# A change to a kernel

A Trainium2 kernel in Tile for eight cores. Each change is traced through the code before it is run; then its result is given, and at the end why.

## The inputs

From the reference program:

~~~python
kernel_name = 'mk_cond_resid_d2_seqx_r4_da0455'
~~~

The reference program's inputs, by name, type and shape, before any split over the cores:

~~~text
x: bfloat16 [2, 1024, 256]
cond_1024: bfloat16 [2, 256]
L0_cond_Wx: bfloat16 [256, 1024]
L0_cond_Wh: bfloat16 [256, 1024]
L0_cond_b: bfloat16 [1024]
L1_cond_W_router: bfloat16 [8, 512]
L1_cond_router_bias: bfloat16 [8]
L1_cond_s_w1: bfloat16 [2, 512, 256]
L1_cond_s_w3: bfloat16 [2, 512, 256]
L1_cond_s_w2: bfloat16 [2, 256, 512]
L1_cond_r_w1: bfloat16 [8, 256, 256]
L1_cond_r_w2: bfloat16 [8, 256, 256]
~~~

## The kernel

This version passes the check below.

~~~python
import concourse.bass as bass
from concourse import mybir
from concourse.masks import make_identity
AF = mybir.ActivationFunctionType
OP = mybir.AluOpType
F32 = mybir.dt.float32
BF = mybir.dt.bfloat16
K = 7
LOW = 5
W = 24
NBS = (76, 76, 64, 64)
STARTS = (0, 76, 152, 216)
NBLK = 4
NT = 280
NEG = -29952.0
ALL = ("core_a", "core_b", "hbm")
GROUP = [list(range(8))]
def input_shard_spec():
    return {
        "L1_cond_r_w1": (ALL, None, None),
        "L1_cond_r_w2": (ALL, None, None),
        "L1_cond_s_w1": ("core_a", ("core_b", "hbm"), None),
        "L1_cond_s_w3": ("core_a", ("core_b", "hbm"), None),
        "L1_cond_s_w2": ("core_a", None, ("core_b", "hbm")),
    }
def kernel(tc, ins, outs):
    nc = tc.nc
    out = outs[0][:, :, :]
    ins = {k: v[tuple(slice(None) for _ in v.shape)] for k, v in ins.items()}
    x = ins["x"].flatten_outer_dims()
    cond = ins["cond_1024"]
    ET = mybir.EngineType
    spid = nc.sync.partition_id()
    own = nc.s_assert_within(spid * 256, 0, 1792, skip_runtime_bounds_check_because="rank is 0 to 7")
    with (
        tc.sbuf_pool(name="sb", bufs=1) as sb,
        tc.psum_pool(name="ps", bufs=1) as pp,
    ):
        def bank(i, dt=F32):
            return pp.tile([128, 512 if dt == F32 else 1024], dt, name=f"bank{i}", tag=f"p{i}")
        xs = sb.tile([128, 2, 256], BF, name="xs")
        xs2 = sb.tile([W, 256], BF, name="xs2")
        wx = sb.tile([128, 2, 1024], BF, name="wx")
        wh = sb.tile([128, 2, 1024], BF, name="wh")
        cT = sb.tile([128, 2], BF, name="cT")
        wxv = ins["L0_cond_Wx"].rearrange("(k p) m -> p k m", p=128)
        whv = ins["L0_cond_Wh"].rearrange("(k p) m -> p k m", p=128)
        dum = sb.tile([1, 1], F32, name="dum")
        nc.gpsimd.memset(dum[:], 0.0)
        c2 = sb.tile([128, 2, 2], BF, name="c2")
        with tc.manual_schedule(engines={ET.Activation}):
            nc.scalar.dma_start(out=wx[:, :, 0:512], in_=wxv[:, :, 0:512])
            with nc.allow_non_contiguous_dma(reason="512 elements"):
                nc.scalar.dma_start(out=c2[:].rearrange("p b k -> p (b k)"), in_=cond.flatten().rearrange("(j p) -> p j", p=128))
            nc.scalar.activation(out=dum[:], in_=dum[:], func=AF.Sigmoid)
        warm = sb.tile([128, 512], BF, name="warm")
        nc.vector.memset(warm[:], 0.0)
        bw = sb.tile([128, 1024], BF, name="bw")
        nc.vector.memset(bw[:], 0.0)
        nc.vector.memset(bw[32:33, 256:512], NEG)
        nc.vector.memset(bw[64:65, 512:768], NEG)
        nc.scalar.dma_start(out=bw[0:1, :], in_=ins["L0_cond_b"][None, :])
        nc.scalar.dma_start(out=wx[:, :, 512:1024], in_=wxv[:, :, 512:1024])
        nc.sync.dma_start(out=xs[:], in_=x[bass.ds(own, 256), :].rearrange("(t p) d -> p t d", p=128))
        off = ((spid % 4 + 3) // 4) * W
        row0 = nc.s_assert_within(spid * 256 - off, 0, 1792, skip_runtime_bounds_check_because="rank is 0 to 7")
        nc.sync.dma_start(out=xs2[:], in_=x[bass.ds(row0, W), :])
        nc.sync.dma_start(out=wh[:], in_=whv)
        vpid = nc.vector.partition_id()
        rw1 = sb.tile([128, 2, 256], BF, name="rw1")
        rw2 = sb.tile([128, 2, 256], BF, name="rw2")
        sw1 = sb.tile([128, 256], BF, name="sw1")
        sw3 = sb.tile([128, 256], BF, name="sw3")
        sw2 = sb.tile([128, 2, 128], BF, name="sw2")
        nc.sync.dma_start(out=rw1[:], in_=ins["L1_cond_r_w1"].rearrange("o (k p) d -> p (o k) d", p=128))
        nc.sync.dma_start(out=rw2[:], in_=ins["L1_cond_r_w2"].rearrange("o (k p) d -> p (o k) d", p=128))
        nc.sync.dma_start(out=sw1[:], in_=ins["L1_cond_s_w1"].flatten_outer_dims())
        nc.sync.dma_start(out=sw3[:], in_=ins["L1_cond_s_w3"].flatten_outer_dims())
        nc.sync.dma_start(out=sw2[:], in_=ins["L1_cond_s_w2"].rearrange("o (k p) h -> p (o k) h", p=128))
        wr = sb.tile([8, 512], BF, name="wr")
        nc.sync.dma_start(out=wr[:], in_=ins["L1_cond_W_router"])
        rb = sb.tile([128, 8], BF, name="rb")
        nc.sync.dma_start(out=rb[:], in_=ins["L1_cond_router_bias"].partition_broadcast(128))
        ident = sb.tile([128, 128], BF, name="ident")
        make_identity(nc, ident[:])
        pw0 = bank(7)
        for _ in range(8):
            nc.tensor.matmul(pw0[:], lhsT=warm[:, 0:128], rhs=warm[:], start=True, stop=True)
        first8 = sb.tile([128, 8], F32, name="first8")
        nc.vector.memset(first8[:], 0.0)
        nc.vector.memset(first8[:, 0:1], 1.0)
        nc.vector.memset(first8[:, 4:5], 1.0)
        rr = [sb.tile([128, 96], BF, name=f"rr{i}") for i in range(2)]
        for i in range(2):
            nc.vector.memset(rr[i][:], 0.0)
            nc.vector.memset(rr[i][0:1, :], 1.0)
        nc.vector.tensor_copy(out=rr[0][32:33, W:W + 1], in_=first8[32:33, bass.ds(vpid, 1)])
        nc.vector.tensor_copy(out=rr[0][64:65, W - 1:W], in_=first8[64:65, bass.ds(vpid, 1)])
        h0T = sb.tile([128, 2], BF, name="h0T")
        order = {ET.PE, ET.Activation, ET.DVE}
        xT = sb.tile([128, 2, NT], BF, name="xT")
        with tc.manual_schedule(engines=order):
            for k in range(2):
                pX = bank(6 + k, BF)
                ks = slice(k * 128, (k + 1) * 128)
                for t in range(2):
                    nc.tensor.transpose(pX[:, W + t * 128:W + (t + 1) * 128], xs[:, t, ks], ident[:])
                nc.tensor.transpose(pX[:, 0:W], xs2[:, ks], ident[:W, :W])
                if k == 0:
                    nc.vector.tensor_copy(out=xT[:, k, :], in_=pX[:, 0:NT])
                else:
                    nc.scalar.copy(out=xT[:, k, :], in_=pX[:, 0:NT])
            nc.vector.tensor_copy(out=cT[:].rearrange("p (o k) -> p o k", o=1), in_=c2[:, bass.ds(vpid // 4, 1), :])
            nc.vector.tensor_scalar(out=h0T[:], in0=cT[:], scalar1=first8[:, bass.ds(vpid, 1)], scalar2=None, op0=OP.mult)
        mine = sb.tile([128, 14 * 128], BF, name="mine")
        every = sb.tile([128, 8, 14 * 128], BF, name="every")
        wrT = sb.tile([128, 4, 8], BF, name="wrT")
        wrF = sb.tile([128, 2, 8], F32, name="wrF")
        blocks = []
        for k in range(2):
            for j in range(2):
                blocks.append(rw1[:, j, k * 128:(k + 1) * 128])
        for k in range(2):
            for j in range(2):
                blocks.append(rw2[:, j, k * 128:(k + 1) * 128])
        for src in (sw1, sw3):
            for k in range(2):
                blocks.append(src[:, k * 128:(k + 1) * 128])
        for j in range(2):
            blocks.append(sw2[:, j, :])
        def prep(g):
            if g == 4:
                pR = bank(6, BF)
                for k in range(4):
                    nc.tensor.transpose(pR[:, k * 8:(k + 1) * 8], wr[:, k * 128:(k + 1) * 128], ident[:8, :8])
                nc.vector.tensor_copy(out=wrT[:].rearrange("p a b -> p (a b)"), in_=pR[:, 0:32])
                nc.vector.tensor_copy(out=wrF[:].rearrange("p a b -> p (a b)"), in_=pR[:, 0:16])
                with tc.collective(replica_groups=GROUP, shared_outs=[every[:]], sems=1) as cc:
                    (recv,) = cc.sems
                    inc = cc.remote_dma_broadcast_einops(every[:], mine[:], remote_sem=recv, repeat="R p f -> S p R f")
                    cc.wait_inc(recv, inc, acquire=[every[:]])
                return
            pW = bank(7 - g % 2, BF)
            lo, hi = (0, 4, 8, 11)[g], (4, 8, 11, 14)[g]
            for j in range(lo, hi):
                nc.tensor.transpose(pW[:, (j - lo) * 128:(j - lo + 1) * 128], blocks[j], ident[:])
            nc.vector.tensor_copy(out=mine[:, lo * 128:hi * 128], in_=pW[:, 0:(hi - lo) * 128])
        pb_ = [bank(b) for b in range(6)]
        def chunk(b, m):
            if m < 6:
                return pb_[b], m * NBS[b]
            return pb_[4 + b // 2], (b % 2) * 2 * NBS[0] + (m - 6) * NBS[b]
        def opens(b, m):
            return m == 0 or (m == 6 and b in (0, 2))
        hl = [sb.tile([128, 2, NT], BF, name=f"hl{i}") for i in range(2)]
        hb = [sb.tile([128, 2, NT], F32, name=f"hb{i}") for i in range(2)]
        db = [sb.tile([128, 2, NT + 1], BF, name=f"db{i}") for i in range(2)]
        for d in db:
            nc.vector.memset(d[:, :, 0:1], 0.0)
        tl = {}
        for nm, w, lead in (("gi", 2, 0), ("gg", 2, 0), ("fo", 4, 1), ("uu", 2, 1), ("tch", 2, 0)):
            for b in range(NBLK):
                for dt in (BF, F32):
                    tl[nm, b, dt] = sb.tile([128, w, NBS[b] + lead], dt, name=f"{nm}{b}{'l' if dt == BF else 'f'}")
        cb = [sb.tile([128, 2, NBS[b] + 1], F32, name=f"cb{b}") for b in range(NBLK)]
        for dt in (BF, F32):
            for b in range(NBLK):
                nc.gpsimd.memset(tl["fo", b, dt][:, 0:2, 0:1], 0.0)
            nc.gpsimd.memset(tl["uu", 0, dt][:, :, 0:1], 0.0)
        def hist(it):
            return hl[it % 2] if it <= LOW else hb[it % 2]
        def front(it, b):
            c0, n = STARTS[b], NBS[b]
            dt = BF if it <= LOW else F32
            gi, gg, fo, uu = (tl[nm, b, dt] for nm in ("gi", "gg", "fo", "uu"))
            chs = (6, 7, 0, 1, 2, 3, 4, 5) if it > 1 or b else (0, 1, 2, 3, 6, 7, 4, 5)
            if it == 2 and b == 0:
                for m in chs:
                    pt, p0 = chunk(b, m)
                    for k in range(2):
                        nc.tensor.matmul(pt[:, p0 + W:p0 + W + 1], lhsT=wh[:, k, m * 128:(m + 1) * 128], rhs=h0T[:, k:k + 1], start=False, stop=False, skip_group_check=True)
            for m in chs:
                pt, p0 = chunk(b, m)
                o_ap = pt[:, p0:p0 + n]
                ms = slice(m * 128, (m + 1) * 128)
                if it == 1:
                    for k in range(2):
                        nc.tensor.matmul(o_ap, lhsT=wx[:, k, ms], rhs=xT[:, k, c0:c0 + n], start=(k == 0 and opens(b, m)), stop=False, skip_group_check=True)
                    nc.tensor.matmul(o_ap, lhsT=bw[:, ms], rhs=rr[min(b, 1)][:, 0:n], start=False, stop=False, skip_group_check=True)
                else:
                    d = db[(it - 1) % 2]
                    for k in range(2):
                        nc.tensor.matmul(o_ap, lhsT=wh[:, k, ms], rhs=d[:, k, c0:c0 + n], start=False, stop=(it == K and k == 1), skip_group_check=True)
            pg, p0 = chunk(b, 6)
            nc.scalar.activation(out=gg[:], in_=pg[:, p0:p0 + 2 * n].rearrange("p (a n) -> p a n", a=2), func=AF.Tanh)
            nc.scalar.activation(out=gi[:], in_=pb_[b][:, 0:2 * n].rearrange("p (a n) -> p a n", a=2), func=AF.Sigmoid)
            nc.scalar.activation(out=fo[:, :, 1:], in_=pb_[b][:, 2 * n:6 * n].rearrange("p (a n) -> p a n", a=4), func=AF.Sigmoid)
        def update(it, b):
            n = NBS[b]
            dt = BF if it <= LOW else F32
            gi, gg, fo, uu = (tl[nm, b, dt] for nm in ("gi", "gg", "fo", "uu"))
            nc.vector.tensor_tensor(out=uu[:, :, 1:], in0=gi[:], in1=gg[:], op=OP.mult)
            if b > 0:
                nc.gpsimd.tensor_copy(out=uu[:, :, 0:1], in_=cb[b - 1][:, :, NBS[b - 1]:NBS[b - 1] + 1])
        def scan(it, b):
            dt = BF if it <= LOW else F32
            fo, uu = tl["fo", b, dt], tl["uu", b, dt]
            nc.vector.tensor_tensor_scan(out=cb[b][:].rearrange("p a n -> p (a n)"), data0=fo[:, 0:2, :].rearrange("p a n -> p (a n)"), data1=uu[:].rearrange("p a n -> p (a n)"), initial=0.0, op0=OP.mult, op1=OP.add)
        x2 = sb.tile([128, 2, 256], BF, name="x2")
        x2f = sb.tile([128, 2, 256], F32, name="x2f")
        def back_act(it, b):
            nc.scalar.activation(out=tl["tch", b, BF if it <= LOW else F32][:], in_=cb[b][:, :, 1:], func=AF.Tanh)
        def hidden(it, b):
            c0, n = STARTS[b], NBS[b]
            dt = BF if it <= LOW else F32
            fo, tch = tl["fo", b, dt], tl["tch", b, dt]
            h = hist(it)[:, :, c0:c0 + n]
            if it == 1:
                dn = db[it % 2][:, :, c0 + 1:c0 + n + 1]
                nc.vector.tensor_tensor(out=dn, in0=fo[:, 2:4, 1:], in1=tch[:], op=OP.mult)
                nc.gpsimd.tensor_copy(out=h, in_=dn)
            else:
                nc.vector.tensor_tensor(out=h, in0=fo[:, 2:4, 1:], in1=tch[:], op=OP.mult)
        def delta(it, b):
            c0, n = STARTS[b], NBS[b]
            h = hist(it)[:, :, c0:c0 + n]
            if it == 1:
                return
            if it < K:
                (nc.gpsimd if it == K - 1 else nc.vector).tensor_tensor(out=db[it % 2][:, :, c0 + 1:c0 + n + 1], in0=h, in1=hist(it - 1)[:, :, c0:c0 + n], op=OP.subtract)
            else:
                lo = max(c0, W)
                src = (xT[:, :, lo:c0 + n], hist(it)[:, :, lo:c0 + n])
                (nc.vector if b > 1 else nc.gpsimd).tensor_tensor(out=x2[:, :, lo - W:c0 + n - W], in0=src[0], in1=src[1], op=OP.add)
                nc.gpsimd.tensor_tensor(out=x2f[:, :, lo - W:c0 + n - W], in0=src[0], in1=src[1], op=OP.add)
        slots = [(it, b) for it in range(1, K + 1) for b in range(NBLK)]
        iota = sb.tile([128, 8], F32, name="iota")
        for e in range(8):
            nc.gpsimd.memset(iota[:, e:e + 1], float(e))
        iota_b = iota[:].rearrange("p (o e) -> p o e", o=1).to_broadcast([128, 2, 8])
        s = sb.tile([128, 2, 8], F32, name="s")
        th = sb.tile([128, 2, 8], F32, name="th")
        gates = sb.tile([128, 2, 8], F32, name="gates")
        hall = sb.tile([128, 2, 8, 128], BF, name="hall")
        fin = [sb.tile([128, 256], BF, name=f"fin{t}") for t in range(2)]
        allf = [sb.tile([128, 8, 256], BF, name=f"allf{t}") for t in range(2)]
        nb = [0]
        def rot():
            b_ = (0, 1, 6, 7, 2, 3)[nb[0] % 6]
            nb[0] += 1
            return bank(b_)
        def first_layer(dst, t, srcs):
            for q, pair in enumerate(srcs):
                for k in range(2):
                    nc.tensor.matmul(dst[:, q * 128:(q + 1) * 128], lhsT=pair[k], rhs=x2[:, k, t * 128:(t + 1) * 128], start=(q == 0 and k == 0), stop=(k == 1), skip_group_check=True)
        sh = {}
        def shared(t, g):
            pa, pb = rot(), rot()
            first_layer(pa, t, [[every[:, r, (8 + k) * 128:(9 + k) * 128] for k in range(2)] for r in range(4 * g, 4 * g + 4)])
            first_layer(pb, t, [[every[:, r, (10 + k) * 128:(11 + k) * 128] for k in range(2)] for r in range(4 * g, 4 * g + 4)])
            sl = sb.tile([128, 512], F32, name=f"sl{t}{g}")
            t1 = sb.tile([128, 512], F32, name=f"t1{t}{g}")
            nc.scalar.activation(out=sl[:], in_=pa[:], func=AF.Sigmoid)
            nc.vector.scalar_tensor_tensor(out=t1[:], in0=pa[:], scalar=0.125, in1=sl[:], op0=OP.mult, op1=OP.mult)
            sh[t, g] = pb, t1
        def glu(t, g):
            pb, t1 = sh[t, g]
            nc.vector.tensor_tensor(out=hall[:, t, 4 * g:4 * g + 4, :].rearrange("p a n -> p (a n)"), in0=pb[:], in1=t1[:], op=OP.mult)
        def router(t):
            ts = slice(t * 128, (t + 1) * 128)
            o_ap = pr[:, t * 8:(t + 1) * 8]
            for k in range(2):
                nc.tensor.matmul(o_ap, lhsT=cT[:, k:k + 1].to_broadcast([128, 128]), rhs=wrT[:, 2 + k, :], start=(t == 0 and k == 0), stop=False, skip_group_check=True)
            for k in range(2):
                nc.tensor.matmul(o_ap, lhsT=x2f[:, k, ts], rhs=wrF[:, k, :], start=False, stop=(k == 1), skip_group_check=True)
        def gate():
            nc.scalar.activation(out=s[:].rearrange("p a b -> p (a b)"), in_=pr[:, 0:16], func=AF.Sigmoid)
            sel = sb.tile([128, 2, 8], F32, name="sel")
            nc.vector.tensor_tensor(out=sel[:], in0=s[:], in1=rb[:].rearrange("p (o e) -> p o e", o=1).to_broadcast([128, 2, 8]), op=OP.add)
            mx = sb.tile([128, 2, 8], F32, name="mx")
            ix = sb.tile([128, 2, 8], mybir.dt.uint32, name="ix")
            for t in range(2):
                nc.vector.max(out=mx[:, t, :], in_=sel[:, t, :])
            for t in range(2):
                nc.vector.max_index(out=ix[:, t, :], in_max=mx[:, t, :], in_values=sel[:, t, :])
            ixf = sb.tile([128, 2, 2], F32, name="ixf")
            nc.vector.tensor_copy(out=ixf[:], in_=ix[:, :, 0:2])
            m0 = sb.tile([128, 2, 8], F32, name="m0")
            m1 = sb.tile([128, 2, 8], F32, name="m1")
            g = nc.gpsimd
            nc.vector.tensor_tensor(out=m0[:], in0=iota_b, in1=ixf[:, :, 0:1].to_broadcast([128, 2, 8]), op=OP.is_equal)
            nc.vector.tensor_tensor(out=m1[:], in0=iota_b, in1=ixf[:, :, 1:2].to_broadcast([128, 2, 8]), op=OP.is_equal)
            g.tensor_tensor(out=m0[:], in0=m0[:], in1=m1[:], op=OP.add)
            g.tensor_tensor(out=s[:], in0=s[:], in1=m0[:], op=OP.mult)
            d4 = sb.tile([128, 2, 4], F32, name="d4")
            d2 = sb.tile([128, 2, 2], F32, name="d2")
            den = sb.tile([128, 2, 1], F32, name="den")
            g.tensor_tensor(out=d4[:], in0=s[:, :, 0:4], in1=s[:, :, 4:8], op=OP.add)
            g.tensor_tensor(out=d2[:], in0=d4[:, :, 0:2], in1=d4[:, :, 2:4], op=OP.add)
            g.tensor_tensor(out=den[:], in0=d2[:, :, 0:1], in1=d2[:, :, 1:2], op=OP.add)
            r = sb.tile([128, 2, 1], F32, name="r")
            g.tensor_scalar(out=r[:], in0=den[:], scalar1=1e-9, scalar2=None, op0=OP.add)
            ok = sb.tile([128, 2, 1], F32, name="ok")
            g.tensor_scalar(out=ok[:], in0=den[:], scalar1=1e-9, scalar2=0.25, op0=OP.is_gt, op1=OP.mult)
            half = sb.tile([128, 2, 1], F32, name="half")
            g.tensor_scalar(out=half[:], in0=ok[:], scalar1=-0.5, scalar2=0.125, op0=OP.mult, op1=OP.add)
            g.tensor_tensor(out=m0[:], in0=m0[:], in1=half[:].to_broadcast([128, 2, 8]), op=OP.mult)
            return m0, r, ok
        def gate2(m0, r, ok):
            g = nc.gpsimd
            ri = sb.tile([128, 2, 1], F32, name="ri")
            nc.vector.reciprocal(out=ri[:], in_=r[:])
            g.tensor_tensor(out=r[:], in0=ri[:], in1=ok[:], op=OP.mult)
            g.tensor_tensor(out=s[:], in0=s[:], in1=r[:].to_broadcast([128, 2, 8]), op=OP.mult)
            g.tensor_tensor(out=gates[:], in0=s[:], in1=m0[:], op=OP.add)
        ges = {}
        def routed(t, g):
            ph = rot()
            first_layer(ph, t, [[every[:, e, k * 256 + j * 128:k * 256 + (j + 1) * 128] for k in range(2)] for e in (2 * g, 2 * g + 1) for j in range(2)])
            ge = sb.tile([128, 2, 2, 128], BF, name=f"ge{t}{g}")
            nc.scalar.activation(out=ge[:].rearrange("p e j n -> p (e j n)"), in_=ph[:], func=AF.Gelu)
            ges[t, g] = ge
        def base(t):
            o_ap = po[:, t * 256:(t + 1) * 256]
            for k in range(2):
                nc.tensor.matmul(o_ap[:, k * 128:(k + 1) * 128], lhsT=x2[:, k, t * 128:(t + 1) * 128], rhs=ident[:], start=(t == 0 and k == 0), stop=False, skip_group_check=True)
            for r in range(8):
                nc.tensor.matmul(o_ap, lhsT=hall[:, t, r, :], rhs=every[:, r, 12 * 128:14 * 128], start=False, stop=(r == 7), skip_group_check=True)
            nc.scalar.copy(out=base_sb[t][:], in_=o_ap)
        base_sb = [sb.tile([128, 256], F32, name=f"base{t}") for t in range(2)]
        acc = {}
        def second(t, g):
            py2 = rot()
            for i in range(2):
                e = 2 * g + i
                for j in range(2):
                    nc.tensor.matmul(py2[:, i * 256:(i + 1) * 256], lhsT=ges[t, g][:, i, j, :], rhs=every[:, e, 512 + j * 256:512 + (j + 1) * 256], start=(i == 0 and j == 0), stop=(j == 1), skip_group_check=True)
            for i in range(2):
                e = 2 * g + i
                y, ge = py2[:, i * 256:(i + 1) * 256], gates[:, t, e:e + 1]
                a = acc[t, e] = sb.tile([128, 256], F32, name=f"acc{t}{e}")
                if e in (1, 3, 5):
                    nc.scalar.activation(out=a[:], in_=y, func=AF.Copy, scale=ge)
                    if e > 1:
                        nc.gpsimd.tensor_tensor(out=a[:], in0=a[:], in1=acc[t, e - 2][:], op=OP.add)
                else:
                    prev = {0: base_sb[t], 2: acc.get((t, 0)), 4: acc.get((t, 2)), 6: acc.get((t, 4)), 7: acc.get((t, 5))}[e]
                    nc.vector.scalar_tensor_tensor(out=a[:], in0=y, scalar=ge, in1=prev[:], op0=OP.mult, op1=OP.add)
            if g == 3:
                nc.vector.tensor_tensor(out=fin[t][:], in0=acc[t, 6][:], in1=acc[t, 7][:], op=OP.add)
        outv = out.flatten_outer_dims().rearrange("(r t p) d -> t p r d", t=2, p=128)
        def finish(t):
            with tc.collective(replica_groups=GROUP, shared_outs=[allf[t][:]], sems=1) as cc:
                (recv,) = cc.sems
                inc = cc.remote_dma_broadcast_einops(allf[t][:], fin[t][:], remote_sem=recv, repeat="R p f -> S p R f")
                cc.wait_inc(recv, inc, acquire=[allf[t][:]])
            nc.sync.dma_start(out=outv[t], in_=allf[t][:])
        pd = bank(7)
        with tc.manual_schedule(engines=order):
            for i, (it, b) in enumerate(slots):
                front(it, b)
                if i:
                    back_act(*slots[i - 1])
                back = slots[i - 2] if i > 1 else None
                if back and back[0] > LOW:
                    update(it, b)
                    hidden(*back)
                    scan(it, b)
                    delta(*back)
                else:
                    if back:
                        hidden(*back)
                    update(it, b)
                    if back:
                        delta(*back)
                    scan(it, b)
                if 5 <= i < 9:
                    prep(i - 5)
                if i == 10:
                    prep(4)
            for _ in range(5):
                nc.tensor.matmul(pd[:], lhsT=warm[:, 0:128], rhs=warm[:], start=True, stop=True)
            back_act(*slots[-1])
            for sl_ in slots[-2:]:
                hidden(*sl_)
                delta(*sl_)
            pr = bank(4)
            po = bank(5)
            shared(0, 0)
            shared(0, 1)
            glu(0, 0)
            router(0)
            router(1)
            gt = gate()
            glu(0, 1)
            shared(1, 0)
            gate2(*gt)
            shared(1, 1)
            glu(1, 0)
            glu(1, 1)
            routed(0, 0)
            routed(0, 1)
            base(0)
            routed(0, 2)
            second(0, 0)
            routed(0, 3)
            second(0, 1)
            routed(1, 0)
            second(0, 2)
            routed(1, 1)
            second(0, 3)
            finish(0)
            base(1)
            routed(1, 2)
            second(1, 0)
            routed(1, 3)
            second(1, 1)
            second(1, 2)
            second(1, 3)
            finish(1)
~~~

## The check

Each version is built for the chip and then run in the instruction-level simulator with its race detector on. The run must end, and the outputs must be finite and agree with the reference within bounds. A version can fail by a data race, a semaphore race, a deadlock, NaN or inf, wrong values, a read of memory that it has not written, or a refusal by the build. The simulator fills memory that was never written with NaN and refuses most reads of bytes that still belong to an earlier tile. Tile gives a tile its slot at its first write; tiles of one tag take their slots in the order in which the code first writes them, while other ready work may be reordered; a deadlock over slots is found when the kernel is built.

## Change 1, to the kernel above

~~~diff
--- before.py
+++ after.py
@@ -232,7 +232,6 @@
                 lo = max(c0, W)
                 src = (xT[:, :, lo:c0 + n], hist(it)[:, :, lo:c0 + n])
                 (nc.vector if b > 1 else nc.gpsimd).tensor_tensor(out=x2[:, :, lo - W:c0 + n - W], in0=src[0], in1=src[1], op=OP.add)
-                nc.gpsimd.tensor_tensor(out=x2f[:, :, lo - W:c0 + n - W], in0=src[0], in1=src[1], op=OP.add)
         slots = [(it, b) for it in range(1, K + 1) for b in range(NBLK)]
         iota = sb.tile([128, 8], F32, name="iota")
         for e in range(8):
@@ -384,6 +383,9 @@
             for sl_ in slots[-2:]:
                 hidden(*sl_)
                 delta(*sl_)
+            for t in range(2):
+                ts = slice(W + t * 128, W + (t + 1) * 128)
+                nc.gpsimd.tensor_tensor(out=x2f[:, :, t * 128:(t + 1) * 128], in0=xT[:, :, ts], in1=hist(K)[:, :, ts], op=OP.add)
             pr = bank(4)
             po = bank(5)
             shared(0, 0)
~~~

### Trace

1. Hunk one removes, in `delta`'s `it == K` branch, the per-block `nc.gpsimd.tensor_tensor` that writes `x2f[:, :, lo - W:c0 + n - W]`. Hunk two adds, after the loop over `slots[-2:]`, two gpsimd adds that write `x2f[:, :, 0:128]` and `x2f[:, :, 128:256]` from `xT` and `hist(K)` at columns `W + t*128` to `W + (t+1)*128`. Buffers: `x2f`, `xT`, `hb[1]`. No PSUM bank, semaphore, tag or tile is added.

2. Coverage of the old writes. W = 24. Block 0: lo = 24, end 76, so x2f 0:52. Block 1: 76 to 152, x2f 52:128. Block 2: 152 to 216, x2f 128:192. Block 3: 216 to 280, x2f 192:256. New writes: t = 0 covers xT 24:152 into 0:128; t = 1 covers 152:280 into 128:256. The union is the same 256 columns and the offset of 24 is the same. NT = 280, so the last slice ends at the tile's edge and stays in bounds.

3. Does `hist(K)` name the right buffer? K = 7 > LOW = 5, so `hb[7 % 2]` = `hb[1]`, F32. The old code read `hist(it)` with it = 7, which is the same tile. `hb[0]` holds it = 6. No later iteration overwrites `hb[1]`: slots end at it = 7.

4. Are all columns of `hb[1]` written before the new reads? In the loop, at i the call is `hidden(*slots[i - 2])`. There are 28 slots; i = 27 runs `hidden` on slot 25, which is (7, 1). Slot 24, (7, 0), went at i = 26. Slots 26 and 27, (7, 2) and (7, 3), run in the `slots[-2:]` loop, ahead of the new lines. `hidden(7, b)` writes `h = hb[1][:, :, c0:c0+n]` on the vector engine for each b. So columns 0:280 carry it = 7 values when traced; the t = 0 read needs blocks 0 and 1, the t = 1 read blocks 2 and 3. Each cross-engine dependency is a tile access Tile tracks, so the waits come from it.

5. Is some stale value possible, such as it = 5 in `hb[1]`? LOW = 5 puts it = 5 in `hl[1]`, so `hb[1]` is written only at it = 7. A missing order would show as NaN, but step 4's tracking gives each gpsimd add a wait on DVE.

6. Consumers. `router(t)` reads `x2f[:, k, ts]` as lhsT for t = 0 and 1; both calls come after the added lines in the code, so read-after-write is recorded. `x2` is still written per block in `delta`, so `first_layer` and `base` are unchanged. `ts` inside `router` is a local; the added `ts` in the kernel's scope has its own value. Could it disturb a closure? `router` assigns its own `ts`, and no other helper reads a free `ts`. The added `t` likewise: `shared`, `glu`, `routed`, `base`, `second`, `finish` take t as a parameter, while the `transpose` loop's t is done. `delta` and `front` use none.

7. Manual schedule: `order` holds PE, Activation and DVE, not Pool. The added gpsimd instructions may be placed by the scheduler under their dependencies. Could this form a cycle? They need DVE's `hidden(7, 3)`, which precedes the `shared` work on DVE. PE waits for x2f only at `router`, after `shared(0, 0)` and `shared(0, 1)`, which read `x2`, not x2f. Pool's `gate` operations come downstream of `pr`. `hidden(7, 3)` needs only `tch` and `fo`. No arrow leads back.

8. Legality on Pool: operands are SBUF only, in0 BF16, in1 F32, out F32, the same dtype combination as the removed line, with shape [128, 2, 128] on all three. The Trainium skill bars GpSimd from PSUM; none of these is in PSUM. All start at partition 0. Pool to Pool cross-core reads do not arise: each lane reads its own partition.

9. Numerics: each element of x2f is the same single add of the same two values, at F32. Router scores therefore match exactly, so top-2 selection cannot move through this. `x2` in BF is untouched.

10. Removed waits: the old per-block adds carried only reads of `hb[1]` and `xT`; neither is rewritten later, so no write-after-read order rested on them. The later start of x2f costs time only.

11. The riskiest new access is the t = 1 read of `hb[1][:, :, 152:280]`, which spans blocks 2 and 3; it closes on `for sl_ in slots[-2:]: hidden(*sl_)` standing just ahead. The forecast is that the version passes.

Verdict before the run: it passes the check (chance of passing: 96 in 100).

### Result

The version passed the check.

## Why change 1 passed

A near version read memory that it had not written, or went out of bounds:

~~~text
concourse.bass_interp.WorkerFailure: Worker process crashed during simulation: 1 (exit code 1), 2 (exit code 1), 3 (exit code 1), 4 (exit code 1), 5 (exit code 1), 6 (exit code 1), 7 (exit code 1), 8 (exit code 1)
Worker 1 raised RuntimeError: Attempt to read data for sbuf tensor hb1_199 (id: 35) accessed memory that's uninitialized
(The other workers' errors are in this exception's `raised`, and on stderr.)
~~~

From that version to this one:

~~~diff
--- before.py
+++ after.py
@@ -234,6 +234,4 @@
                 (nc.vector if b > 1 else nc.gpsimd).tensor_tensor(out=x2[:, :, lo - W:c0 + n - W], in0=src[0], in1=src[1], op=OP.add)
         slots = [(it, b) for it in range(1, K + 1) for b in range(NBLK)]
-        for c0, n in ((W, 128), (W + 128, 128)):
-            nc.gpsimd.tensor_tensor(out=x2f[:, :, c0 - W:c0 + n - W], in0=xT[:, :, c0:c0 + n], in1=hist(K)[:, :, c0:c0 + n], op=OP.add)
         iota = sb.tile([128, 8], F32, name="iota")
         for e in range(8):
@@ -386,4 +384,7 @@
                 hidden(*sl_)
                 delta(*sl_)
+            for t in range(2):
+                ts = slice(W + t * 128, W + (t + 1) * 128)
+                nc.gpsimd.tensor_tensor(out=x2f[:, :, t * 128:(t + 1) * 128], in0=xT[:, :, ts], in1=hist(K)[:, :, ts], op=OP.add)
             pr = bank(4)
             po = bank(5)
~~~

The rule that decides it comes from the Tile notes and the message. Tile builds read-after-write dependencies from the accesses as the code issues them, so a read issued before its writer gets no edge to it.

The new adds read `hist(K)`, which is `hb[1]` because K = 7 exceeds `LOW = 5`. Only `hidden(7, b)` writes that tile, in four blocks. Blocks 0 and 1 are issued in the slot loop, at i = 26 and 27. Blocks 2 and 3 are issued by `for sl_ in slots[-2:]`.

The added loop stands just after that, so each gpsimd add depends on vector writes already issued. The t = 1 add is the exposed one: its columns 152:280 are exactly blocks 2 and 3, the last written.

The near version issued the same sums right after `slots = [...]`, before any `hidden` call. By then `xT` was filled but `hb[1]` had no writer. Its message names `hb1_199` as uninitialized, which fits the tile read through `hist(K)`. The lines that differ are the removed pair and the added three.

The new position also precedes `router(0)` and `router(1)`, the readers of `x2f`. The two slices cover the 256 columns that the four removed block adds covered, with the same operands.

On a chip. No chip run of this version is shown, and a pass in the simulator leaves that open.

The trace in hindsight. The forecast was right. Step 4 decided it, by placing every `hidden(7, b)` ahead of the new reads; steps 2 and 6 close coverage and the later reader. The pass fits step 7's finding that the unlisted Pool queue makes no cycle. One clause of step 5 is off: a read with no order after its writer need not show as NaN, for the near version's early read stopped the run with an uninitialized-read error. The forecast does not rest on that clause.

To carry over. When per-block work is merged into one later operation in Tile, check that the merged read is issued after the last block's writer and before the first consumer, and that its slices cover all the blocks.
